# A change to a kernel

A Trainium2 kernel in raw Bass. Each change is traced through the code before it is run; then its result is given, and at the end why.

## The inputs

From the reference program:

~~~python
kernel_name = 'mk_vit_tower_cls_d1_tok_img768_r4_8ad60f'
~~~

The reference program's inputs, by name, type and shape:

~~~text
x: float32 [64, 3, 224, 224]
cls_tok: float32 [1, 1, 192]
L0_tok_W: float32 [192, 768]
L0_tok_b: float32 [192]
L0_attn_W_in: float32 [192, 768]
L0_attn_conv_w: float32 [4, 384, 384]
L0_attn_conv_b: float32 [384]
L0_attn_W_x: float32 [384, 32]
L0_attn_W_dt: float32 [384, 384]
L0_attn_b_dt: float32 [384]
L0_attn_A_log: float32 [384, 16]
L0_attn_D: float32 [384]
L0_attn_W_out: float32 [384, 192]
L0_attn_gamma: float32 [192]
L0_attn_beta: float32 [192]
L0_ffn_switch_w: float32 [192, 8]
L0_ffn_switch_b: float32 [8]
L0_ffn_w1: float32 [8, 192, 768]
L0_ffn_b1: float32 [8, 768]
L0_ffn_w2: float32 [8, 768, 192]
L0_ffn_b2: float32 [8, 192]
~~~

## The kernel

This version passes the check below. Parts that the changes do not touch are left out, as marked.

~~~python
from contextlib import ExitStack
import concourse.bass as bass
from concourse import mybir
F32 = mybir.dt.float32
I32 = mybir.dt.int32
BF16 = mybir.dt.bfloat16
U32 = mybir.dt.uint32
ALU = mybir.AluOpType
ACT = mybir.ActivationFunctionType
AX = mybir.AxisListType
ds = bass.ds
P = 128
IMAGES = 64
PAIRS = IMAGES // 2
PATCHES = 196
L = PATCHES + 1
TOK = IMAGES * L
N2 = 2 * L
H0 = 99
HSTEP = L - H0
DIM = 192
DLO = DIM - P
PD = 768
KP = PD // P
INNER = 384
MB = INNER // P
NS = 16
# ... lines 28 to 33 left out
COLS = 2 * IMAGES
# ... lines 35 to 44 left out
FOLDED = range(6)
SUMS = NS - len(FOLDED)
C_ON_POOL = (0, 2, 4, 6, 8, 10)
C_ON_DVE = tuple(s for s in range(NS) if s not in C_ON_POOL)
PIECES = (0, 2, 3)
POOL_SET = 8 + 2 * GRING
def need(eng, sem, count):
    if not isinstance(count, int) or count > 0:
        eng.wait_ge(sem, count)
def sums_until(s):
    return s + 1 - sum(1 for k in FOLDED if 2 * k <= s)
def build(nc, x, cls_tok, tok_w, tok_b, w_inx, w_zlo, w_zhi, conv_w, conv_b, w_x, w_dt, b_dt, a_log, d_skip, w_out, gamma,
# ... lines 57 to 60 left out
    with ExitStack() as ctx:
        def sb(name, shape, dt=F32):
            return ctx.enter_context(nc.sbuf_tensor(name, shape, dt))
        def sem(name):
            return ctx.enter_context(nc.semaphore(name))
        ident = sb("ident", [P, P])
        wtok = sb("wtok", [P, KP, DIM])
        v_lo = sb("v_lo", [P, TAPS, INNER])
        v_hi = sb("v_hi", [P, 2, INNER])
        wz_lo = sb("wz_lo", [P, INNER])
        wz_hi = sb("wz_hi", [DLO, INNER])
        wx = sb("wx", [P, MB, 4, 2 * NS])
        pick = sb("pick", [P, 2 * NS, P], BF16)
        wdt = sb("wdt", [P, MB, INNER])
        wout = sb("wout", [P, MB, DIM])
# ... lines 76 to 81 stand in the diff
        bet = sb("bet", [H0, DIM])
        sww_lo = sb("sww_lo", [P, E])
        sww_hi = sb("sww_hi", [DLO, E])
# ... lines 85 to 91 stand in the diff
            for k in shape:
                n *= k
            v = arena[0:parts, at[0]:at[0] + n]
            at[0] += n + n % 2
            if len(shape) == 2:
                v = v.rearrange("p (a b) -> p a b", a=shape[0])
            elif len(shape) == 3:
                v = v.rearrange("p (a b c) -> p a b c", a=shape[0], b=shape[1])
            elif len(shape) == 4:
                v = v.rearrange("p (a b c d) -> p a b c d", a=shape[0], b=shape[1], c=shape[2])
            return v
        patches = carve(P, KP, 2, L)
# ... lines 104 to 108 left out
        xz = [carve(P, 2 * MB, N2) for _ in range(2)]
        spv = carve(P, MB, N2)
        spe = carve(P, MB, N2)
        spl = carve(P, MB, N2)
        spt = carve(P, MB, N2)
        delta = [carve(P, MB, N2) for _ in range(2)]
        du = [carve(P, MB, N2) for _ in range(2)]
        bcf = carve(P, N2)
        c_copy = [carve(P, N2) for _ in C_ON_POOL]
        bc3 = [carve(P, L).bitcast(BF16) for _ in range(2)]
        y = carve(P, MB, N2)
        decay = [carve(P, MB, 2, L) for _ in range(A_BUFS)]
        hb_at = at[0]
        hb = [carve(P, MB, N2) for _ in range(B_BUFS)]
        rows = [carve(H0, 4, 2 * DIM) for _ in range(2)]
        h2_lo = carve(P, 4, H0)
        h2_hi = carve(DLO, 4, H0)
# ... lines 126 to 129 left out
        raw_taps = arena[:, hb_at:hb_at + TAPS * MB * INNER].rearrange("p (t k n) -> p t k n", t=TAPS, k=MB)
        raw_win = y.rearrange("p a b -> p (a b)")[:, 0:MB * DIM].rearrange("p (k n) -> p k n", k=MB)
        a_end = at[0]
        at[0] = 0
# ... lines 134 to 151 left out
        before = carve(H0, H0)
# ... lines 153 to 170 left out
        ggate = [carve(P, 2, 2) for _ in range(GRING)]
        wp = [carve(P, FF + KF * DIM + KF) for _ in range(2)]
        w1h = [carve(DLO, FF) for _ in range(2)]
        b2r = [carve(P, DIM) for _ in range(2)]
        g_lo = [carve(P, TS) for _ in range(2)]
        g_hi = [carve(DLO, TS) for _ in range(2)]
# ... lines 177 to 183 stand in the diff
        ps_k = pb[5:7]
        ps_t = pb[7]
        ps_g = pb[3:5]
        s_const = sem("consts_landed")
        s_taps = sem("raw_taps_landed")
        s_pool0 = sem("pool_consts_set")
# ... lines 190 to 196 left out
        s_tokmm = sem("tok_product_done")
        s_hres = sem("residual_copied")
        s_h = sem("h_ready")
# ... lines 200 to 207 left out
        s_gev = sem("front_product_copied")
        s_x = sem("x_ready")
        s_z = sem("z_ready")
        s_bcrest = sem("bc_rest_ready")
        s_bcmid = sem("bc_second_part_ready")
        s_bc3 = sem("bc_parts_ready")
        s_bb = sem("b_spread")
        s_cb = sem("c_spread")
        s_spa = sem("softplus_abs")
        s_spe = sem("softplus_exp")
# ... lines 218 to 224 stand in the diff
        s_bx = sem("bx_ready")
        s_scan = sem("scan_done")
        s_mul = sem("hc_ready")
        s_mulp = sem("hc_by_gpsimd_ready")
        s_cc = sem("c_copied")
        s_fold = sem("hc_folded")
        s_pow = [sem(f"deviation_ready{i}") for i in range(3)]
        s_onorm = sem("out_normalised")
        s_ysum = sem("state_sum_done")
        s_yev = sem("y_ready")
        s_ysz = sem("y_gated")
        s_opmm = sem("out_product_done")
# ... lines 237 to 283 left out
        BC, DT, Z = MB, MB + 1, 2 * MB + 1
        def bank(t):
            return ps_k[t - Z] if Z <= t < Z + 2 else ps_t
        def o_tile(c):
            return ps_k[c // 2][0:H0, (c % 2) * DIM:(c % 2 + 1) * DIM]
# ... lines 289 to 300 left out
        def _(sp):
            for dst, src in (
                (wtok[:, :, :], tok_w), (wz_lo[:, :], w_zlo), (wz_hi[:, :], w_zhi), (wdt[:, :, :], w_dt),
                (wout[:, :, :], w_out), (cb[:, :], conv_b), (bdt[:, :], b_dt), (dsk[:, :], d_skip), (neg_a[:, :, :], a_log),
                (tok_bias[:, 0, :], tok_b.partition_broadcast(H0)), (tok_bias[:, 1, :], tok_b.partition_broadcast(H0)),
# ... lines 306 to 308 left out
            ):
                sp.dma_start(dst, src).then_inc(s_const, 16)
# ... lines 311 to 313 left out
            sp.dma_start(tok_bias[0:1, 0, :], cls_tok).then_inc(s_clsrow, 16)
            def load_patches(n):
                need(sp, s_tokmm, 2 * n)
                sp.dma_start(patches[:, :, :, 1:L], x[ds(n, 1)].rearrange("o p k b n -> (o p) k b n")
                             if not isinstance(n, int) else x[n]).then_inc(s_patch, 16)
            def store_rows(n, r):
                sp.wait_ge(s_rows, n + 1)
                t = rows_dram[ds(n * N2, N2), :].rearrange("(b t) d -> t b d", b=2)
# ... lines 322 to 334 left out
            with sp.Fori(4, PAIRS - 3, 2) as i:
                body(i, 0, True)
                body(i + 1, 1, True)
            body(PAIRS - 2, 0, False)
            body(PAIRS - 1, 1, False)
            store_rows(PAIRS - 1, 1)
# ... lines 341 to 365 left out
            for r in range(2):
                sp.wait_ge(s_stored[r], 16 * PAIRS)
# ... lines 368 to 370 left out
        def _(pool):
            pool.memset(ident[:, :], 0.0).then_inc(s_pool0, 1)
            pool.memset(minus_half[:, :], -0.5).then_inc(s_pool0, 1)
            pool.wait_ge(s_pool0, 2)
            pool.affine_select(out=ident[:, :], in_=ident[:, :], compare_op=ALU.not_equal, fill=1.0, base=0,
                               pattern=[[-1, P]], channel_multiplier=1).then_inc(s_pool0, 1)
            def rstd(n, which):
                s_in, mv, rs, nb, s_out = ((s_ve1, mv1, rs1, nb1, s_rs1), (s_ve2, mv2, rs2, nb2, s_rs2),
                                           (s_ve3, mv3, rs3, nb3, s_rs3))[which - 1]
                pool.wait_ge(s_in, n + 1)
                pool.tensor_tensor(rs[:, :], mv[:, :, 1], minus_half[0:H0, :], ALU.pow).then_inc(s_pow[which - 1], 1)
                pool.wait_ge(s_pow[which - 1], n + 1)
                pool.tensor_tensor(nb[:, :], mv[:, :, 0], rs[:, :], ALU.mult).then_inc(s_out, 1)
            def times_c(n, s):
                x = C_ON_POOL.index(s)
                pool.wait_ge(s_scan, NS * n + s + 1)
                pool.wait_ge(s_cc, len(C_ON_POOL) * n + x + 1)
# ... lines 388 to 393 stand in the diff
                a, b = hb[2 * k % B_BUFS], hb[(2 * k + 1) % B_BUFS]
                pool.tensor_tensor(b[:, :, :], a[:, :, :], b[:, :, :], ALU.add).then_inc(s_fold, 1)
            def apply_gamma(n, r):
                pool.wait_ge(s_onorm, n + 1)
                v = rows[r][:, :, 0:DIM]
                pool.tensor_tensor(v, v, gam[:, :].unsqueeze(1).to_broadcast([H0, 4, DIM]), ALU.mult).then_inc(s_gam, 1)
            def gate_y(n, r):
                pool.wait_ge(s_yev, MB * (n + 1))
                pool.wait_ge(s_z, n + 1)
                pool.tensor_tensor(y[:, :, :], y[:, :, :], xz[r][:, MB:2 * MB, :], ALU.mult).then_inc(s_ysz, 1)
            def add_beta(n):
                pool.wait_ge(s_hres, n + 1)
                pool.tensor_tensor(hres[:, :, :], hres[:, :, :], bet[:, :].unsqueeze(1).to_broadcast([H0, 4, DIM]),
                                   ALU.add).then_inc(s_hbeta, 1)
            def add_residual(n, r):
                pool.wait_ge(s_gam, n + 1)
# ... lines 410 to 417 stand in the diff
                pool.tensor_tensor(du[r][:, :, :], delta[r][:, :, :], xz[r][:, 0:MB, :], ALU.mult).then_inc(s_du, 1)
            def body(i, r, front, tokens):
                back = not isinstance(i, int) or i >= 1
                o = 1 - r
                for j in range(NS):
                    if back:
                        if j == 1:
                            gate_y(i - 1, o)
                        if j == 2:
                            add_beta(i - 1)
                        if j == 5:
                            rstd(i - 1, 2)
                        if j == 6:
                            apply_gamma(i - 1, o)
# ... lines 432 to 452 stand in the diff
                body(i, 0, True, True)
                body(i + 1, 1, True, True)
            body(PAIRS - 2, 0, True, False)
            body(PAIRS - 1, 1, False, False)
            n = PAIRS - 1
            gate_y(n, 1)
            add_beta(n)
            rstd(n, 2)
            apply_gamma(n, 1)
            add_residual(n, 1)
            rstd(n, 3)
            pool.wait_ge(s_stored[0], 16 * PAIRS)
            pool.wait_ge(s_stored[1], 16 * PAIRS)
            pool.wait_ge(s_lg, PAIRS)
# ... lines 467 to 531 left out
        def _(act):
# ... lines 533 to 535 left out
            act.activation(neg_a[:, :, :], neg_a[:, :, :], ACT.Copy, scale=-1.0).then_inc(s_nega, 1)
            def decays(n, r, s):
                b = s % A_BUFS
                if s == 0:
                    act.wait_ge(s_delta, n + 1)
                need(act, s_scan, NS * n + s - A_BUFS + 1)
                for m in range(MB):
# ... lines 543 to 548 stand in the diff
                act.activation(hres[:, :, :], h[r][:, :, :], ACT.Copy).then_inc(s_hres, 1)
            def normalise(n, dst, src, rs, nb, s_rs, s_out):
                act.wait_ge(s_rs, n + 1)
                for c in range(4):
                    ins = act.activation(dst(c), src(c), ACT.Identity, scale=rs[:, c:c + 1], bias=nb[:, c:c + 1])
                ins.then_inc(s_out, 1)
# ... lines 555 to 563 left out
            def copy_front_t(n, b):
# ... lines 565 to 567 left out
                act.activation(t_lo[:, b, 1:L + 1], ps_k[b][:, 0:L], ACT.Copy)
                act.activation(t_hi[0:DLO, b, 1:L + 1], ps_k[b][0:DLO, L:2 * L], ACT.Copy)
                act.activation(t_hi[DLO:P, b, 0:L], ps_k[b][0:DLO, L:2 * L], ACT.Copy).then_inc(s_trf_copied, 1)
            def copy_c(n, s):
                x = C_ON_POOL.index(s)
                act.wait_ge(s_cb, NS * n + s + 1)
                need(act, s_mulp, len(C_ON_POOL) * (n - 1) + x + 1)
                act.activation(c_copy[x], ps_c[:, 0:N2], ACT.Copy).then_inc(s_cc, 1)
            def copy_product(n, r, t):
                act.wait_ge(s_gmm, 10 * n + t + 1)
                src = bank(t)[:, 0:N2]
                if t < BC:
                    if t == 0:
                        need(act, s_yev, MB * (n - 1))
                        need(act, s_du, n - 1)
                    ins = act.activation(xz[r][:, t, :], src, ACT.Identity, bias=cb[:, t:t + 1])
                elif t == BC:
                    need(act, s_cb, NS * (n - 1))
                    need(act, s_bc3, n)
                    act.activation(bcf, src, ACT.Copy)
                    ins = act.activation(bc3[r], src, ACT.Copy)
                elif t < Z:
# ... lines 590 to 602 stand in the diff
            def silu_z(n, r):
                act.wait_ge(s_gev, 10 * (n + 1))
                act.activation(xz[r][:, MB:2 * MB, :], xz[r][:, MB:2 * MB, :], ACT.Silu).then_inc(s_z, 1)
            def softplus(n):
                act.wait_ge(s_gev, 10 * n + Z)
                act.activation(spe[:, :, :], spe[:, :, :], ACT.Exp, scale=-1.0).then_inc(s_spe, 1)
                act.wait_ge(s_spe, n + 1)
                act.activation(spl[:, :, :], spe[:, :, :], ACT.Ln, bias=1.0).then_inc(s_spl, 1)
            def copy_back_t(n, b):
# ... lines 612 to 614 left out
                act.activation(h2_lo[:, 2 * b:2 * b + 2, :], ps_t[:, 0:2 * H0], ACT.Copy)
                act.activation(h2_hi[:, 2 * b:2 * b + 2, :], ps_t[0:DLO, 2 * H0:4 * H0], ACT.Copy).then_inc(s_trb_copied, 1)
            def body(i, r, front, tokens):
                back = not isinstance(i, int) or i >= 1
                o = 1 - r
                n = i + 1
                for j in range(NS):
                    if j == 0:
                        copy_product(i, r, Z + 2)
                        if front:
                            copy_front_t(n, 0)
                            copy_front_t(n, 1)
                    if front:
                        for t in {2: (0,), 5: (1,), 7: (2,), 9: (BC,), 10: (DT,), 11: (DT + 1,), 12: (DT + 2,),
                                  14: (Z,), 15: (Z + 1,)}.get(j, ()):
# ... lines 630 to 641 stand in the diff
                        row_norm(i - 1, o)
                    if back and j == 13:
                        copy_back_t(i - 1, 0)
                    if back and j == 13:
                        copy_back_t(i - 1, 1)
                    if j in C_ON_POOL:
                        copy_c(i, j)
                    if j + LEAD < NS:
                        decays(i, r, j + LEAD)
                    elif front:
                        decays(n, o, j + LEAD - NS)
# ... lines 653 to 665 stand in the diff
                decays(0, 0, s)
            for i in range(4):
                body(i, i % 2, True, True)
            with act.Fori(4, PAIRS - 3, 2) as i:
                body(i, 0, True, True)
# ... lines 671 to 676 stand in the diff
            copy_back_t(PAIRS - 1, 1)
            act.wait_ge(s_exin, 1)
            act.activation(ex, ex, ACT.Exp).then_inc(s_exout, 1)
            def tile_copies(k, r):
                act.wait_ge(s_mtr, k + 1)
                need(act, s_m1, KF * (k - 1))
                act.activation(g_lo[r], ps_t[:, 0:TS], ACT.Copy)
                act.activation(g_hi[r], ps_t[0:DLO, TS:2 * TS], ACT.Copy).then_inc(s_mtc, 1)
            def gelus(k, r):
                b1 = wp[r][:, FF + KF * DIM:]
                need(act, s_m2, 2 * (k - 1))
                for f in range(KF):
                    act.wait_ge(s_m1, KF * k + f + 1)
                    act.activation(hid[r][:, f, :], (ps_y + ps_g[0:1])[f % 4][:, 0:TS], ACT.Gelu,
                                   bias=b1[:, f:f + 1]).then_inc(s_hid, 1)
# ... lines 692 to 702 left out
        def _(pe):
            pe.wait_ge(s_taps, 32)
            n = 0
            for k in range(TAPS):
                for lo, m in ((0, P), (P, DLO)):
# ... lines 708 to 713 left out
            VPROD = n
            def tok(n, b, first, last):
                if first == 0:
                    if b == 0:
                        pe.wait_ge(s_patch, 16 * (n + 1))
                    need(pe, s_trf_copied, 2 * n)
# ... lines 720 to 727 stand in the diff
                if b == 0:
                    pe.wait_ge(s_hn, n + 1)
                need(pe, s_gev, 10 * (n - 1) + Z + 1 + b)
                for f in (1, 0):
                    c = f * HSTEP
                    pe.transpose(ps_k[b][:, c:c + H0], hn[:, 2 * b + f, 0:P], ident[0:H0, 0:H0])
                    mm = pe.transpose(ps_k[b][0:DLO, L + c:L + c + H0], hn[:, 2 * b + f, P:DIM], ident[0:H0, 0:H0])
                mm.then_inc(s_trf, 1)
            def product(n, r, t, first=0, last=6):
                o = bank(t)
                if first == 0:
                    if t == 0:
                        pe.wait_ge(s_trf_copied, 2 * (n + 1))
                    if t == BC:
                        pe.wait_ge(s_x, n + 1)
                    if t in (Z, Z + 1):
                        need(pe, s_h, min(n + 2, PAIRS) if isinstance(n, int) else n + 2)
                    elif t == Z + 2:
                        need(pe, s_lg, n - 1)
                        pe.wait_ge(s_gev, 10 * n + Z)
                    else:
                        need(pe, s_gev, 10 * n + t)
                if t < BC:
                    c = slice(t * P, (t + 1) * P)
                    for k in range(first, last):
                        if k < TAPS:
                            mm = pe.matmul(o[:, 0:N2], v_lo[:, k, c], t_lo[:, :, k:k + L], start=(k == 0), stop=False)
                        else:
                            k2 = k - TAPS
                            mm = pe.matmul(o[:, 0:N2], v_hi[:, k2, c], t_hi[:, :, 2 * k2:2 * k2 + L], start=False,
                                           stop=(k2 == 1))
                elif t == BC:
                    for k in range(MB):
                        mm = pe.matmul(o[:, 0:N2], wx[:, k].rearrange("p c n -> p (c n)"), xz[r][:, k, :], start=(k == 0),
                                       stop=(k == MB - 1))
                elif t < Z:
                    for k in range(MB):
                        mm = pe.matmul(o[:, 0:N2], wdt[:, k, (t - DT) * P:(t - DT + 1) * P], xz[r][:, k, :],
                                       start=(k == 0), stop=(k == MB - 1))
                else:
                    c = slice((t - Z) * P, (t - Z + 1) * P)
                    pe.matmul(o[:, 0:N2], wz_lo[:, c], t_lo[:, :, 1:L + 1], start=True, stop=False)
                    mm = pe.matmul(o[:, 0:N2], wz_hi[:, c], t_hi[0:DLO, :, 1:L + 1], start=False, stop=True)
                if last == 6:
                    mm.then_inc(s_gmm, 1)
            def spread_b(n, r, s):
                if s == 0:
                    pe.wait_ge(s_bc3, n + 1)
                need(pe, s_bx, NS * n + s)
                pe.matmul(ps_b[:, 0:N2], pick[:, s, :], bc3[r], start=True, stop=True).then_inc(s_bb, 1)
            def spread_c(n, r, s):
                c_used(pe, n if s else n - 1, (s - 1) % NS)
                pe.matmul(ps_c[:, 0:N2], pick[:, NS + s, :], bc3[r], start=True, stop=True).then_inc(s_cb, 1)
            def state_sum(n, s):
                if sums_until(s) == 1:
                    need(pe, s_yev, MB * n)
                if s // 2 in FOLDED:
                    pe.wait_ge(s_fold, len(FOLDED) * n + s // 2 + 1)
                else:
                    c_applied(pe, n, s)
                for m in range(MB):
# ... lines 789 to 794 stand in the diff
                    if isinstance(n, int) and n >= PAIRS - 2:
                        pe.wait_ge(s_gev, 10 * PAIRS)
                        pe.wait_ge(s_onorm, n)
                    else:
                        pe.wait_ge(s_trf_copied, 2 * (n + 3))
                for f in range(2):
                    c = b * L + f * HSTEP
                    for k in range(MB):
                        mm = pe.matmul(ps_k[b][0:H0, f * DIM:(f + 1) * DIM], y[:, k, c:c + H0], wout[:, k, :],
                                       start=(k == 0), stop=(k == MB - 1))
                mm.then_inc(s_opmm, 1)
            def back_t(n, r, b):
                if b == 0:
                    pe.wait_ge(s_rows, n + 1)
                    pe.wait_ge(s_gev, min(10 * (n + 2) + Z, 10 * PAIRS) if isinstance(n, int) else 10 * (n + 2) + Z)
                need(pe, s_trb_copied, 2 * n + b)
                for f in range(2):
                    src = rows[r][:, 2 * b + f, DIM:2 * DIM]
                    pe.transpose(ps_t[:, f * H0:(f + 1) * H0], src[:, 0:P], ident[0:H0, 0:H0])
                    mm = pe.transpose(ps_t[0:DLO, (2 + f) * H0:(3 + f) * H0], src[:, P:DIM], ident[0:H0, 0:H0])
# ... lines 815 to 822 left out
            def body(i, r, front, tokens):
                back = not isinstance(i, int) or i >= 1
                o = 1 - r
                n = i + 1
                for j in range(NS):
                    if back and j == 2:
                        out_product(i - 1, 0)
                    if back and j == 3:
                        out_product(i - 1, 1)
                    if back and j == 14:
                        router(i - 1)
                    if front:
                        for args in {0: ((0, 0, 3),), 1: ((0, 3, 6),), 2: ((1, 0, 1),), 3: ((1, 1, 2),), 4: ((1, 2, 6),),
                                     5: ((2, 0, 3),), 6: ((2, 3, 6),), 8: ((BC,),), 9: ((DT,),), 10: ((DT + 1,),),
                                     11: ((DT + 2,),), 13: ((Z,),), 14: ((Z + 1,),), 15: ((Z + 2,),)}.get(j, ()):
                            product(n, o, *args)
                    if tokens:
# ... lines 840 to 842 left out
                    if back and j == 12:
                        back_t(i - 1, o, 0)
                    if back and j == 13:
                        back_t(i - 1, o, 1)
                    if tokens and j == 15:
                        front_t(i + 2, 0)
                        front_t(i + 2, 1)
                    if j + 2 < NS:
                        spread_b(i, r, j + 2)
                    elif front:
                        spread_b(n, o, j + 2 - NS)
                    if j + 1 < NS:
                        spread_c(i, r, j + 1)
                    elif front:
                        spread_c(n, o, 0)
                    if j >= 2 and j % 2 == 0 and j // 2 - 1 in FOLDED:
# ... lines 859 to 864 stand in the diff
            pe.wait_ge(s_vcopy, VPROD + 2)
            tok(0, 0, 0, 2 * KP)
            tok(0, 1, 0, 2 * KP)
            front_t(0, 0)
            front_t(0, 1)
            tok(1, 0, 0, 2 * KP)
            tok(1, 1, 0, 2 * KP)
# ... lines 872 to 880 left out
            with pe.Fori(4, PAIRS - 3, 2) as i:
                body(i, 0, True, True)
                body(i + 1, 1, True, True)
            body(PAIRS - 2, 0, True, False)
            body(PAIRS - 1, 1, False, False)
            n = PAIRS - 1
# ... lines 887 to 891 left out
            def rank(src):
                for half in range(2):
                    v = src.rearrange("p e c -> p (e c)")[:, half * 512:(half + 1) * 512]
                    pe.matmul(ps_k[half][0:H0, :], before, v, start=True, stop=True)
                    mm = pe.matmul(ps_g[half][0:H0, :], every, v, start=True, stop=True)
                mm.then_inc(s_ranked, 1)
            pe.wait_ge(s_pool0, 3 + POOL_SET + 2)
            pe.wait_ge(s_lg, PAIRS)
            pe.wait_ge(s_ohr, 1)
            rank(oh)
            with pe.Fori(0, BISECT, 1) as t:
                pe.wait_ge(s_cnt, t + 1)
                pe.matmul(ps_y[0][0:H0, 0:E], every, cnt, start=True, stop=True).then_inc(s_bis, 1)
            pe.wait_ge(s_cnt, BISECT + 1)
            pe.matmul(ps_y[0][0:H0, 0:E], every, cnt, start=True, stop=True).then_inc(s_bis, 1)
            pe.wait_ge(s_tie, 1)
            rank(sel)
            def tile_t(k, g):
                pe.wait_ge(s_gat[g], 64 * ((k - g) // GRING + 1) if isinstance(k, int) else 64 // GRING * (k - g) + 64)
                need(pe, s_mtc, k)
                for f in range(2):
                    pe.transpose(ps_t[:, f * P:(f + 1) * P], grow[g][:, f, DIM:DIM + P], ident[:, :])
                    mm = pe.transpose(ps_t[0:DLO, TS + f * P:TS + (f + 1) * P], grow[g][:, f, DIM + P:2 * DIM], ident[:, :])
                mm.then_inc(s_mtr, 1)
            def hidden(k, r):
                pe.wait_ge(s_w[r], 48 * ((k - r) // 2 + 1) if isinstance(k, int) else 24 * (k - r) + 48)
                pe.wait_ge(s_mtc, k + 1)
                for f in range(KF):
                    o = (ps_y + ps_g[0:1])[f % 4][:, 0:TS]
                    need(pe, s_hid, KF * k + f - 3)
                    c = slice(f * P, (f + 1) * P)
                    pe.matmul(o, wp[r][:, c], g_lo[r], start=True, stop=False)
                    pe.matmul(o, w1h[r][:, c], g_hi[r], start=False, stop=True).then_inc(s_m1, 1)
            def expert_out(k, r):
                w2 = wp[r][:, FF:FF + KF * DIM].rearrange("p (f d) -> p f d", f=KF)
                need(pe, s_mbias, k)
                for f in range(2):
                    for c in range(KF):
                        if f == 0:
                            pe.wait_ge(s_hid, KF * k + c + 1)
                        mm = pe.matmul(ps_k[f][:, 0:DIM], hid[r][:, c, f * P:(f + 1) * P], w2[:, c, :], start=(c == 0),
# ... lines 933 to 947 left out
        def _(dve):
# ... lines 949 to 951 left out
            for b in range(A_BUFS):
                ins = dve.memset(decay[b][:, :, :, 0:1], 0.0)
            ins.then_inc(s_dve0, 1)
            n = 0
            for k in range(TAPS):
# ... lines 957 to 960 left out
                o = v_hi[0:DLO, k // 2, :] if k % 2 == 0 else v_hi[DLO:P, k // 2, :]
                dve.tensor_copy(o, ps_g[n % 2][0:DLO, 0:INNER]).then_inc(s_vcopy, 1)
                n += 1
            dve.wait_ge(s_const, 16 * CONSTS)
            dve.wait_ge(s_clsrow, 16)
            dve.memset(rows[0][:, :, :], 0.0).then_inc(s_vcopy, 1)
            dve.memset(rows[1][:, :, :], 0.0).then_inc(s_vcopy, 1)
            dve.memset(pick[:, :, :], 0.0).then_inc(s_pick, 1)
            dve.wait_ge(s_pool0, 3)
# ... lines 970 to 984 stand in the diff
                for c in range(4):
                    ins = dve.bn_stats(st[:, c, :], src(c))
                ins.then_inc(s_st, 1)
                dve.wait_ge(s_clsrow, 16)
                dve.wait_ge(s_st, n + 1)
                for c in range(4):
                    ins = dve.bn_aggr(mv[:, c, :], st[:, c, :])
                ins.then_inc(s_mv, 1)
                dve.wait_ge(s_mv, n + 1)
# ... lines 994 to 1000 stand in the diff
                    dve.wait_ge(s_du, n + 1)
                dve.wait_ge(s_bb, NS * n + s + 1)
                u, m = (s - B_BUFS, n) if s >= B_BUFS else (s - B_BUFS + NS, n - 1)
                if u % 2 == 0 and u // 2 in FOLDED:
                    need(dve, s_fold, len(FOLDED) * m + u // 2 + 1)
                else:
                    need(dve, s_ysum, SUMS * m + sums_until(u))
                dve.tensor_tensor(hb[s % B_BUFS][:, :, :], du[r][:, :, :],
                                  ps_b[:, 0:N2].unsqueeze(1).to_broadcast([P, MB, N2]), ALU.mult).then_inc(s_bx, 1)
            def scan(n, s):
                b, a = s % B_BUFS, s % A_BUFS
                dve.wait_ge(s_a, NS * n + s + 1)
                dve.wait_ge(s_bx, NS * n + s + 1)
                v = hb[b].rearrange("p m t -> p (m t)")
                dve.tensor_tensor_scan(v, decay[a].rearrange("p m b t -> p (m b t)"), v, 0.0, ALU.mult,
                                       ALU.add).then_inc(s_scan, 1)
            def times_c(n, s):
                dve.wait_ge(s_scan, NS * n + s + 1)
# ... lines 1019 to 1041 stand in the diff
            def row_stats(n, r):
                stats(n, lambda c: rows[r][:, c, 0:DIM], st3, mv3, s_h2, s_st3, s_mv3, s_ve3)
            def take_logits(n):
                dve.wait_ge(s_lgmm, n + 1)
                dve.tensor_tensor(logits[:, ds(4 * n, 4), :], ps_t[0:H0, 0:4 * E].rearrange("p (c e) -> p c e", c=4),
                                  swb[:, :].unsqueeze(1).to_broadcast([H0, 4, E]), ALU.add).then_inc(s_lg, 1)
            def softplus_t(n):
# ... lines 1049 to 1064 stand in the diff
                for j in range(NS):
                    scan(i, j)
                    if j + 1 < NS:
                        bx(i, r, j + 1)
                    elif front:
                        bx(i + 1, o, 0)
# ... lines 1071 to 1079 stand in the diff
                            row_stats(i - 1, o)
# ... lines 1081 to 1100 stand in the diff
            with dve.Fori(4, PAIRS - 3, 2) as i:
                body(i, 0, True, True)
                body(i + 1, 1, True, True)
# ... lines 1104 to 1111 stand in the diff
            steps = [0]
            def link(ins):
                steps[0] += 1
                ins.then_inc(s_d, 1)
                dve.wait_ge(s_d, steps[0])
            def by_column(v):
                return v.unsqueeze(1).to_broadcast([H0, E, COLS])
            def by_expert(v):
                return v.unsqueeze(2).to_broadcast([H0, E, COLS])
            def last(v):
                return v.unsqueeze(2).to_broadcast([H0, COLS, E])
            dve.wait_ge(s_stored[0], 16 * PAIRS)
            dve.wait_ge(s_stored[1], 16 * PAIRS)
            dve.wait_ge(s_pool0, 3 + POOL_SET + 2)
            dve.wait_ge(s_lg, PAIRS)
            link(dve.tensor_reduce(exv, logits[:, :, :], AX.X, ALU.max))
            dve.tensor_tensor(ex, logits[:, :, :], last(exv), ALU.subtract).then_inc(s_exin, 1)
            dve.wait_ge(s_exout, 1)
            link(dve.tensor_reduce(exv, ex, AX.X, ALU.max))
            link(dve.tensor_reduce(rsum, ex, AX.X, ALU.add))
            link(dve.reciprocal(rsum, rsum))
            link(dve.tensor_tensor(prob, exv, rsum, ALU.mult))
            sel_c = sel.rearrange("p e c -> p (e c)").rearrange("p (c e) -> p c e", e=E)
            link(dve.tensor_tensor(sel_c, ex, last(exv), ALU.is_ge))
            link(dve.tensor_tensor(sel_c, sel_c, weights8.unsqueeze(1).to_broadcast([H0, COLS, E]), ALU.mult))
            link(dve.tensor_reduce(vmax, sel_c, AX.X, ALU.max))
            link(dve.tensor_tensor(oh, sel_c.rearrange("p c e -> p e c"), by_column(vmax), ALU.is_equal))
            link(dve.tensor_tensor(oh, oh, by_column(valid), ALU.mult))
            dve.tensor_tensor(member, oh, by_column(prob), ALU.mult).then_inc(s_ohr, 1)
            def ranks(times):
                dve.wait_ge(s_ranked, times)
                for e in range(E):
                    c = (e % 4) * COLS
                    ins = dve.tensor_tensor_scan(tot[:, e, :], one_cols, ps_g[e // 4][0:H0, c:c + COLS], 0.0, ALU.mult,
                                                 ALU.add)
                link(ins)
                for half in range(2):
                    v = slice(half * 4, half * 4 + 4)
                    ins = dve.tensor_tensor(place[:, v, :], tot[:, v, :], ps_g[half][0:H0, :].rearrange(
                        "p (e c) -> p e c", e=4), ALU.subtract)
                link(ins)
                for half in range(2):
                    v = slice(half * 4, half * 4 + 4)
                    ins = dve.tensor_tensor(place[:, v, :], place[:, v, :], ps_k[half][0:H0, :].rearrange(
                        "p (e c) -> p e c", e=4), ALU.add)
                link(ins)
# ... lines 1158 to 1160 left out
            link(dve.tensor_scalar(n_e, n_e, float(TS - 1), None, ALU.add))
# ... lines 1162 to 1164 left out
            link(dve.tensor_tensor_scan(tile_end, one_cols[:, 0:E], tiles_e, 0.0, ALU.mult, ALU.add))
            link(dve.tensor_tensor(base_e, tile_end, tiles_e, ALU.subtract))
            link(dve.tensor_scalar(base_e, base_e, float(TS), None, ALU.mult))
            link(dve.tensor_tensor(place, place, by_expert(base_e), ALU.add))
            link(dve.tensor_tensor(place, place, oh, ALU.mult))
            link(dve.tensor_reduce(destf, place.rearrange("p e c -> p c e"), AX.X, ALU.add))
# ... lines 1171 to 1175 left out
            link(dve.scalar_tensor_tensor(out=destf, in0=destf, scalar=float(SC), in1=vmax, op0=ALU.mult, op1=ALU.add))
            link(dve.tensor_scalar(vmax, valid, -65536.0, 65536.0, ALU.mult, ALU.add))
            link(dve.tensor_tensor(destf, destf, vmax, ALU.add))
            link(dve.tensor_copy(desti, destf))
            link(dve.tensor_tensor(tile_cmp, tile_no.unsqueeze(2).to_broadcast([1, TILES, E]),
                                   tile_end[0:1, :].unsqueeze(1).to_broadcast([1, TILES, E]), ALU.is_ge))
            link(dve.tensor_reduce(tile_no, tile_cmp, AX.X, ALU.add))
# ... lines 1183 to 1196 left out
            def halve(t):
                c = [base + PER * t]
                def chain(ins):
                    c[0] = c[0] + 1
                    ins.then_inc(s_d, 1)
                    dve.wait_ge(s_d, c[0])
                chain(dve.tensor_tensor(mid_t, lo_t, hi_t, ALU.add))
                chain(dve.tensor_scalar(mid_t, mid_t, 0.5, None, ALU.mult))
                chain(dve.tensor_tensor(sel, member, by_expert(mid_t), ALU.is_ge))
                dve.tensor_reduce(cnt, sel, AX.X, ALU.add).then_inc(s_cnt, 1)
                dve.wait_ge(s_bis, t + 1)
                total = ps_y[0][0:H0, 0:E]
                dve.scalar_tensor_tensor(out=lo_c, in0=total, scalar=float(CAP), in1=mid_t, op0=ALU.is_ge, op1=ALU.mult)
                chain(dve.scalar_tensor_tensor(out=hi_c, in0=total, scalar=float(CAP), in1=mid_t, op0=ALU.is_ge,
                                               op1=ALU.add))
# ... lines 1212 to 1223 left out
            dve.tensor_reduce(cnt, sel, AX.X, ALU.add).then_inc(s_cnt, 1)
            dve.wait_ge(s_bis, BISECT + 1)
            link(dve.tensor_scalar(room, ps_y[0][0:H0, 0:E], -1.0, float(CAP), ALU.mult, ALU.add))
            link(dve.tensor_tensor(sel, member, by_expert(lo_t), ALU.is_equal))
            dve.tensor_tensor(sel, sel, oh, ALU.mult).then_inc(s_tie, 1)
            ranks(2)
            link(dve.tensor_tensor(place, place, by_expert(room), ALU.is_lt))
            link(dve.tensor_tensor(place, place, sel, ALU.mult))
            link(dve.tensor_tensor(sel, member, by_expert(lo_t), ALU.is_gt))
            link(dve.tensor_tensor(place, place, sel, ALU.add))
            link(dve.tensor_reduce(vmax, place.rearrange("p e c -> p c e"), AX.X, ALU.add))
            link(dve.tensor_tensor(gates[:, :, 0], prob, vmax, ALU.mult))
            link(dve.tensor_scalar(vmax, vmax, -1.0, 1.0, ALU.mult, ALU.add))
            dve.tensor_tensor(gates[:, :, 1], prob, vmax, ALU.mult).then_inc(s_gate, 1)
# ... lines 1238 to 1244 left out
            def kept_input(k, g, r):
                dve.wait_ge(s_gat[g], 64 * ((k - g) // GRING + 1) if isinstance(k, int) else 64 // GRING * (k - g) + 64)
                for f in range(2):
                    ins = dve.scalar_tensor_tensor(out=mt[r][:, f, :], in0=grow[g][:, f, DIM:2 * DIM],
                                                   scalar=ggate[g][:, f, 1:2], in1=grow[g][:, f, 0:DIM], op0=ALU.mult,
                                                   op1=ALU.add)
                ins.then_inc(s_keepx, 1)
            def finish(k, g, r):
# ... lines 1253 to 1255 left out
                for f in range(2):
                    dve.wait_ge(s_m2, 2 * k + f + 1)
                    ins = dve.tensor_tensor(mo[r][:, f, :], ps_k[f][:, 0:DIM], b2r[r], ALU.add)
                ins.then_inc(s_mbias, 1)
                dve.wait_ge(s_mbias, k + 1)
                dve.wait_ge(s_keepx, k + 1)
                for f in range(2):
                    ins = dve.scalar_tensor_tensor(out=mo[r][:, f, :], in0=mo[r][:, f, :], scalar=ggate[g][:, f, 0:1],
                                                   in1=mt[r][:, f, :], op0=ALU.mult, op1=ALU.add)
                ins.then_inc(s_mo[g], 1)
# ... lines 1266 to 1280 left out
def kernel(x, cls_tok, L0_tok_W, L0_tok_b, L0_attn_W_in, L0_attn_conv_w, L0_attn_conv_b, L0_attn_W_x, L0_attn_W_dt,
# ... lines 1282 to 1299 left out
    xt = a(x).reshape(PAIRS, 2, 3, side, 16, side, 16).transpose(0, 2, 4, 6, 1, 3, 5)
    xt = xt.reshape(PAIRS, KP, P, 2, PATCHES).transpose(0, 2, 1, 3, 4)
    arrays = {
        "x": xt,
        "cls_tok": a(cls_tok).reshape(1, DIM),
        "tok_w": blocks(a(L0_tok_W).T, KP),
# ... lines 1306 to 1332 left out
~~~

## The check

Each version is built for the chip and then run in the instruction-level simulator with its race detector on. The run must end, and the outputs must be finite and agree with the reference within bounds. A version can fail by a data race, a semaphore race, a deadlock, NaN or inf, wrong values, a read of memory that it has not written, or a refusal by the build. The simulator fills memory that was never written with NaN and refuses most reads of bytes that still belong to an earlier tile.

## Change 1, to the kernel above

~~~diff
--- before.py
+++ after.py
@@ -76,6 +76,7 @@
         cb = sb("cb", [P, MB])
         bdt = sb("bdt", [P, MB])
         dsk = sb("dsk", [P, MB])
+        skip_diag = sb("skip_diag", [P, MB, P])
         neg_a = sb("neg_a", [P, MB, NS])
         tok_bias = sb("tok_bias", [H0, 2, DIM])
         gam = sb("gam", [H0, DIM])
@@ -85,7 +86,7 @@
         swb = sb("swb", [H0, E])
         minus_half = sb("minus_half", [P, 4])
         logits = sb("logits", [H0, COLS, E])
-        arena = sb("arena", [P, 42500])
+        arena = sb("arena", [P, 38200])
         at = [0]
         def carve(parts, *shape):
             n = 1
@@ -177,7 +178,7 @@
         hid = [carve(P, KF, TS) for _ in range(2)]
         mo = [carve(P, 2, DIM) for _ in range(2)]
         mt = [carve(P, 2, DIM) for _ in range(2)]
-        assert max(a_end, at[0]) <= 42500, (a_end, at[0])
+        assert max(a_end, at[0]) <= 38200, (a_end, at[0])
         pb = [ctx.enter_context(nc.psum_tensor(f"bank{i}", [P, 512], F32)) for i in range(8)]
         ps_y = pb[0:3]
         ps_b, ps_c = pb[3:5]
@@ -218,7 +219,7 @@
         s_spt = sem("softplus_rounded")
         s_spc = sem("softplus_rest")
         s_spl = sem("softplus_ln")
-        s_spd = sem("softplus_sum")
+        s_spd = sem("softplus_e_added")
         s_delta = sem("delta_ready")
         s_du = sem("du_ready")
         s_a = sem("decay_ready")
@@ -388,6 +389,14 @@
                 v = hb[s % B_BUFS]
                 pool.tensor_tensor(v[:, :, :], v[:, :, :], c_copy[x].unsqueeze(1).to_broadcast([P, MB, N2]),
                                    ALU.mult).then_inc(s_mulp, 1)
+            def split_bc(n, r, step):
+                half, last = slice(DLO, P), slice(P - 2 * NS, P)
+                if step == 0:
+                    pool.wait_ge(s_gev, 10 * n + BC + 1)
+                    pool.tensor_tensor(bcf[half], bcf[half], bc3[r][half], ALU.subtract).then_inc(s_bcrest, 1)
+                else:
+                    pool.wait_ge(s_bcmid, n + 1)
+                    pool.tensor_tensor(bc3[r][last], bcf[last], bc3[r][last], ALU.subtract).then_inc(s_bc3, 1)
             def fold(n, k):
                 c_applied(pool, n, 2 * k)
                 c_applied(pool, n, 2 * k + 1)
@@ -410,8 +419,11 @@
                 pool.wait_ge(s_hbeta, n + 1)
                 pool.tensor_tensor(rows[r][:, :, 0:DIM], rows[r][:, :, 0:DIM], hres[:, :, :], ALU.add).then_inc(s_h2, 1)
             def softplus_rest(n):
+                pool.wait_ge(s_spe, n + 1)
+                pool.tensor_tensor(spv[:, :, :], spv[:, :, :], spe[:, :, :], ALU.add).then_inc(s_spd, 1)
                 pool.wait_ge(s_spt, n + 1)
-                pool.tensor_tensor(spt[:, :, :], spe[:, :, :], spt[:, :, :], ALU.subtract).then_inc(s_spc, 1)
+                pool.wait_ge(s_spd, n + 1)
+                pool.tensor_tensor(spv[:, :, :], spv[:, :, :], spt[:, :, :], ALU.subtract).then_inc(s_spc, 1)
             def make_du(n, r):
                 pool.wait_ge(s_delta, n + 1)
                 need(pool, s_bx, NS * (n - 1))
@@ -432,21 +444,25 @@
                             add_residual(i - 1, o)
                         if j == 8:
                             rstd(i - 1, 3)
+                    if front and j in (9, 12):
+                        split_bc(i + 1, o, j // 12)
                     if front and j == 13:
                         softplus_rest(i + 1)
                     if j in C_ON_POOL:
                         times_c(i, j)
+                    if front and j == 13:
+                        make_du(i + 1, o)
                     if tokens and j == 13:
                         rstd(i + 2, 1)
-                    if front and j == 13:
-                        make_du(i + 1, o)
                     if j % 2 and j // 2 in FOLDED:
                         fold(i, j // 2)
             pool.wait_ge(s_dve0, CLEAR)
             rstd(0, 1)
-            rstd(1, 1)
+            for step in range(2):
+                split_bc(0, 0, step)
             softplus_rest(0)
             make_du(0, 0)
+            rstd(1, 1)
             for i in range(4):
                 body(i, i % 2, True, True)
             with pool.Fori(4, PAIRS - 3, 2) as i:
@@ -543,6 +559,18 @@
                     d = delta[r][:, m, :].rearrange("p (b t) -> p b t", b=2)[:, :, 1:L]
                     ins = act.activation(decay[b][:, m, :, 1:L], d, ACT.Exp, scale=neg_a[:, m, s:s + 1])
                 ins.then_inc(s_a, 1)
+            def take_y(n):
+                act.wait_ge(s_ysum, SUMS * (n + 1))
+                need(act, s_opmm, 2 * n)
+                for m in range(MB):
+                    act.activation(y[:, m, :], ps_y[m][:, 0:N2], ACT.Copy).then_inc(s_yev, 1)
+            def embed(n, r, b):
+                need(act, s_hres, n - 1)
+                act.wait_ge(s_tokmm, 2 * n + b + 1)
+                ins = act.activation(h[r][:, 2 * b:2 * b + 2, :], ps_k[b][0:H0, 0:2 * DIM].rearrange(
+                    "p (f d) -> p f d", f=2), ACT.Copy)
+                if b:
+                    ins.then_inc(s_h, 1)
             def copy_residual(n, r):
                 need(act, s_h2, n)
                 act.wait_ge(s_h, n + 1)
@@ -590,13 +618,16 @@
                     m = t - DT
                     if m == 0:
                         need(act, s_delta, n)
-                    act.activation(spv[:, m, :], src, ACT.Identity, bias=bdt[:, m:m + 1])
+                    act.activation(spv[:, m, :], src, ACT.Relu, bias=bdt[:, m:m + 1])
                     ins = act.activation(spe[:, m, :], src, ACT.Abs, bias=bdt[:, m:m + 1])
                 else:
                     if t == Z:
                         need(act, s_ysz, n - 1)
                     ins = act.activation(xz[r][:, MB + t - Z, :], src, ACT.Copy)
                 ins.then_inc(s_gev, 1)
+            def middle_bc(n, r):
+                act.wait_ge(s_bcrest, n + 1)
+                act.activation(bc3[r][DLO:P], bcf[DLO:P], ACT.Copy).then_inc(s_bcmid, 1)
             def silu_x(n, r):
                 act.wait_ge(s_gev, 10 * n + BC)
                 act.activation(xz[r][:, 0:MB, :], xz[r][:, 0:MB, :], ACT.Silu).then_inc(s_x, 1)
@@ -630,12 +661,18 @@
                             copy_product(n, o, t)
                         if j == 7:
                             silu_x(n, o)
+                        if j == 11:
+                            middle_bc(n, o)
                         if j == 12:
                             softplus(n)
+                    if tokens and j in (11, 12):
+                        embed(i + 2, r, j - 11)
                     if j == 7:
                         silu_z(i, r)
                     if j == 9:
                         copy_residual(i, r)
+                    if back and j == 1:
+                        take_y(i - 1)
                     if back and j == 6:
                         out_norm(i - 1, o)
                     if back and j == 9:
@@ -653,13 +690,18 @@
                     if tokens and j == 14:
                         front_norm(i + 2, r)
             act.wait_ge(s_dve0, CLEAR)
+            embed(0, 0, 0)
+            embed(0, 0, 1)
             front_norm(0, 0)
             copy_front_t(0, 0)
             copy_front_t(0, 1)
+            embed(1, 1, 0)
+            embed(1, 1, 1)
             for t in range(Z + 2):
                 if t == BC:
                     silu_x(0, 0)
                 copy_product(0, 0, t)
+            middle_bc(0, 0)
             softplus(0)
             front_norm(1, 1)
             for s in range(LEAD):
@@ -671,6 +713,7 @@
                 body(i + 1, 1, True, True)
             body(PAIRS - 2, 0, True, False)
             body(PAIRS - 1, 1, False, False)
+            take_y(PAIRS - 1)
             out_norm(PAIRS - 1, 1)
             row_norm(PAIRS - 1, 1)
             copy_back_t(PAIRS - 1, 0)
@@ -720,8 +763,11 @@
                     need(pe, s_onorm, n - 2)
                 for a in range(first, last):
                     f, c = a // KP, a % KP
+                    if c == 0:
+                        pe.matmul(ps_k[b][0:H0, f * DIM:(f + 1) * DIM], ident[0:H0, 0:H0], tok_bias[:, f, :], start=True,
+                                  stop=False)
                     mm = pe.matmul(ps_k[b][0:H0, f * DIM:(f + 1) * DIM], patches[:, c, b, f * HSTEP:f * HSTEP + H0],
-                                   wtok[:, c, :], start=(c == 0), stop=(c == KP - 1))
+                                   wtok[:, c, :], start=False, stop=(c == KP - 1))
                 if last == 2 * KP:
                     mm.then_inc(s_tokmm, 1)
             def front_t(n, b):
@@ -789,6 +835,9 @@
                     mm = pe.matmul(ps_y[m][:, 0:N2], ident[:, :], hb[s % B_BUFS][:, m, :], start=(sums_until(s) == 1),
                                    stop=(s == NS - 1))
                 mm.then_inc(s_ysum, 1)
+            def skip_term(r):
+                for m in range(MB):
+                    pe.matmul(ps_y[m][:, 0:N2], skip_diag[:, m, :], xz[r][:, m, :], start=False, stop=False)
             def out_product(n, b):
                 if b == 0:
                     pe.wait_ge(s_ysz, n + 1)
@@ -859,6 +908,8 @@
                         state_sum(i, j - 1)
                     if j // 2 not in FOLDED:
                         state_sum(i, j)
+                    if j == 13:
+                        skip_term(r)
             pe.wait_ge(s_const, 16 * CONSTS)
             pe.wait_ge(s_pool0, 3)
             pe.wait_ge(s_dve0, CLEAR)
@@ -970,15 +1021,10 @@
             dve.wait_ge(s_pick, 1)
             for q in PIECES:
                 v = slice(q * 2 * NS, (q + 1) * 2 * NS)
-                ins = dve.tensor_copy(pick[v, :, :], ident[v, v].unsqueeze(2).to_broadcast([2 * NS, 2 * NS, P]))
+                dve.tensor_copy(pick[v, :, :], ident[v, v].unsqueeze(2).to_broadcast([2 * NS, 2 * NS, P]))
+            for m in range(MB):
+                ins = dve.tensor_scalar(skip_diag[:, m, :], ident[:, :], dsk[:, m:m + 1], None, ALU.mult)
             ins.then_inc(s_dve0, 1)
-            def embed(n, r):
-                need(dve, s_hres, n - 1)
-                for b in range(2):
-                    dve.wait_ge(s_tokmm, 2 * n + b + 1)
-                    ins = dve.tensor_tensor(h[r][:, 2 * b:2 * b + 2, :], ps_k[b][0:H0, 0:2 * DIM].rearrange(
-                        "p (f d) -> p f d", f=2), tok_bias[:, :, :], ALU.add)
-                ins.then_inc(s_h, 1)
             def stats(n, src, st, mv, s_in, s_st, s_mv, s_ve):
                 if s_in is not None:
                     dve.wait_ge(s_in, n + 1)
@@ -994,7 +1040,6 @@
                 dve.tensor_scalar(mv[:, :, 0], mv[:, :, 0], -1.0, None, ALU.mult)
                 dve.tensor_scalar(mv[:, :, 1], mv[:, :, 1], EPS, None, ALU.add).then_inc(s_ve, 1)
             def front_stats(n, r):
-                embed(n, r)
                 stats(n, lambda c: h[r][:, c, :], st1, mv1, s_h, s_st1, s_mv1, s_ve1)
             def bx(n, r, s):
                 if s == 0:
@@ -1019,23 +1064,6 @@
                 dve.wait_ge(s_cb, NS * n + s + 1)
                 dve.tensor_tensor(hb[s % B_BUFS][:, :, :], hb[s % B_BUFS][:, :, :],
                                   ps_c[:, 0:N2].unsqueeze(1).to_broadcast([P, MB, N2]), ALU.mult).then_inc(s_mul, 1)
-            def split_bc(n, r, step):
-                half, last = slice(DLO, P), slice(P - 2 * NS, P)
-                if step == 0:
-                    dve.wait_ge(s_gev, 10 * n + BC + 1)
-                    dve.tensor_tensor(bcf[half], bcf[half], bc3[r][half], ALU.subtract).then_inc(s_bcrest, 1)
-                elif step == 1:
-                    dve.wait_ge(s_bcrest, n + 1)
-                    dve.tensor_copy(bc3[r][half], bcf[half]).then_inc(s_bcmid, 1)
-                else:
-                    dve.wait_ge(s_bcmid, n + 1)
-                    dve.tensor_tensor(bc3[r][last], bcf[last], bc3[r][last], ALU.subtract).then_inc(s_bc3, 1)
-            def take_y(n, r, m):
-                dve.wait_ge(s_ysum, SUMS * (n + 1))
-                if m == 0:
-                    need(dve, s_opmm, 2 * n)
-                dve.scalar_tensor_tensor(out=y[:, m, :], in0=xz[r][:, m, :], scalar=dsk[:, m:m + 1],
-                                         in1=ps_y[m][:, 0:N2], op0=ALU.mult, op1=ALU.add).then_inc(s_yev, 1)
             def out_stats(n):
                 dve.wait_ge(s_opmm, 2 * (n + 1))
                 stats(n, o_tile, st2, mv2, None, s_st2, s_mv2, s_ve2)
@@ -1049,16 +1077,11 @@
                 dve.wait_ge(s_spe, n + 1)
                 need(dve, s_delta, n)
                 dve.tensor_scalar(spt[:, :, :], spe[:, :, :], 1.0, -1.0, ALU.add, ALU.add).then_inc(s_spt, 1)
-            def softplus_sum(n, r):
+            def make_delta(n, r):
                 dve.wait_ge(s_spl, n + 1)
-                dve.scalar_tensor_tensor(out=spv[:, :, :].rearrange("p a b -> p (a b)"),
-                                         in0=spv[:, :, :].rearrange("p a b -> p (a b)"), scalar=0.0,
-                                         in1=spl[:, :, :].rearrange("p a b -> p (a b)"), op0=ALU.max,
-                                         op1=ALU.add).then_inc(s_spd, 1)
-                dve.wait_ge(s_spd, n + 1)
                 dve.wait_ge(s_spc, n + 1)
                 need(dve, s_a, NS * (n - 1))
-                dve.tensor_tensor(delta[r][:, :, :], spv[:, :, :], spt[:, :, :], ALU.add).then_inc(s_delta, 1)
+                dve.tensor_tensor(delta[r][:, :, :], spv[:, :, :], spl[:, :, :], ALU.add).then_inc(s_delta, 1)
             def body(i, r, front, tokens):
                 back = not isinstance(i, int) or i >= 1
                 o = 1 - r
@@ -1071,9 +1094,6 @@
                     if j in C_ON_DVE:
                         times_c(i, j)
                     if back:
-                        if j == 0:
-                            for m in range(MB):
-                                take_y(i - 1, o, m)
                         if j == 4:
                             out_stats(i - 1)
                         if j == 7:
@@ -1081,20 +1101,16 @@
                         if j == 14:
                             take_logits(i - 1)
                     if front:
-                        if 9 <= j < 12:
-                            split_bc(i + 1, o, j - 9)
                         if j == 12:
                             softplus_t(i + 1)
                         if j == 13:
-                            softplus_sum(i + 1, o)
-                    if tokens and j == 12:
+                            make_delta(i + 1, o)
+                    if tokens and j == 13:
                         front_stats(i + 2, r)
             front_stats(0, 0)
             front_stats(1, 1)
-            for step in range(3):
-                split_bc(0, 0, step)
             softplus_t(0)
-            softplus_sum(0, 0)
+            make_delta(0, 0)
             bx(0, 0, 0)
             for i in range(4):
                 body(i, i % 2, True, True)
@@ -1104,8 +1120,6 @@
             body(PAIRS - 2, 0, True, False)
             body(PAIRS - 1, 1, False, False)
             n = PAIRS - 1
-            for m in range(MB):
-                take_y(n, 1, m)
             out_stats(n)
             row_stats(n, 1)
             take_logits(n)
~~~

### Trace

1. The hunks in order.
- New tensor `skip_diag` [128, 3, 128] F32, 1536 B per partition; `arena` and its assert go from 42500 to 38200.
- `s_spd` is renamed.
- Pool gains `split_bc` steps 0 and 1 (`bcf`, `bc3`, `s_gev`, `s_bcrest`, `s_bcmid`, `s_bc3`), called at j=9 and j=12. `softplus_rest` now works in `spv` (`s_spe`, `s_spd`, `s_spt`, `s_spc`). `make_du` moves before `rstd(.,1)`.
- ACT gains `take_y` (j=1; `ps_y`, `y`, `s_yev`), `embed` (j=11, 12; `ps_k`, `h`, `s_h`) and `middle_bc` (j=11). `spv` is written by Relu.
- PE `tok` seeds `ps_k[b]` with `ident` times `tok_bias`; `skip_term` at j=13 adds into `ps_y`.
- DVE builds `skip_diag`, loses `embed`, `split_bc`, `take_y`; `softplus_sum` becomes `make_delta`; `front_stats` moves to j=13.

2. Space. The arena shrinks by 17200 B and 1536 B are added. The carves at lines 104 to 108 and 126 to 176 are partly left out, so the assert against 38200 cannot be summed.

3. Softplus values. Old: max(v,0) + spl + (e − t). New: relu(v) + e − t, then + spl: the same sum. Pool's add reads `spv` after `s_spe >= n+1`, which follows `act.wait_ge(s_gev, 10 * n + Z)`. ACT's Ln only reads `spe` beside it. The next write of `spv` and `spe` waits `need(act, s_delta, n)`, and `make_delta` waits on `s_spc`, behind both pool instructions. `spt` is rewritten after `need(dve, s_delta, n)`. Each buffer has its wait.

4. Does the Relu write of `spv` for m=2 get covered? `s_gev` rides on the Abs after it. The Trainium skill, page "PSUM — Partial Sum Buffer", calls the ScalarE queue strict FIFO and says an attached update fires on completion of its instruction; the pair is unchanged in shape from the Identity version, and only the function and first reader differ. The reader is behind `s_gev` through `s_spe`.

5. `tok`. For f=0 the identity matmul has start=True on columns 0:192, six matmuls accumulate; f=1 starts on 192:384 only after f=0's group has ended, so clearing the bank's bits harms no open group. `tok_bias` row 0 arrives under `s_clsrow`; PE waits `s_vcopy >= VPROD + 2`, and those two memsets follow `dve.wait_ge(s_clsrow, 16)`. Operands are SBUF F32, K=99. Ordered.

6. `skip_term(r)`. In body(i), `state_sum(i,1)` at j=2 has `sums_until(1) = 2 − 1 = 1`, so start=True; stop comes at s=15. The skip matmul at j=13 lies inside the group on the same columns and adds diag(dsk)·x. It reads `xz[r][:, 0:3]` after PE's `s_x >= i+1` wait in `product(i, ., BC)`. The next write, `copy_product(i+2, r, 0)`, waits `s_yev >= 3(i+1)`, from `take_y(i)` behind `s_ysum >= 10(i+1)`; matmuls complete in program order. `skip_diag` is covered by `s_dve0`, still one increment, assuming `CLEAR` (left out) counts it.

7. `take_y` on ACT. `y` is rewritten after `need(act, s_opmm, 2 * n)`. In ACT body(i), `take_y(i−1)` at j=1 precedes `copy_product(i+1, o, 0)` at j=2, which needs `s_yev >= 3i`: met by its own queue. PE's `state_sum(i,1)` waits for the same count before reusing `ps_y`.

8. `embed`. For n=2, body(0): j=11 waits `s_tokmm >= 5`, j=12 waits 6 and raises `s_h` to 3. `s_hres >= 1` comes from `copy_residual(0)` at j=9. PE's `product(1, ., Z)` at j=13 waits `s_h >= 3` before writing `ps_k[0]`. Old readers of `h[r]` (pair n−2) precede `copy_residual(n−2)` via `front_norm`. The placement of `tok` (lines 840 to 842) is left out.

9. Prologue deadlock? ACT runs `embed(0)`, `front_norm(0)`, `copy_front_t(0,·)`, `embed(1)`; PE's `tok(1,b)` needs `s_trf_copied >= 2`, raised before `embed(1)`. Pool: `rstd(0,1)`, split step 0 (`s_gev >= 4`), step 1 waits `s_bcmid >= 1`. ACT's `middle_bc(0,0)` follows `copy_product` t=0..8; t=7 needs PE's `s_h >= 2`, already raised. None of these needs `s_bc3 >= 1` (`need(act, s_bc3, 0)` is empty). DVE's `front_stats(1,1)` precedes `softplus_t(0)`, and pool's `rstd(1,1)` comes before ACT's need in `front_norm(1,1)` is final. Does `stats(1)` overwrite `mv1` while `rstd(0,1)` reads it? `s_h >= 2` comes from `embed(1,1,1)`, after ACT's `s_rs1 >= 1` wait. No cycle; PE lines 872 to 880 are left out.

10. Steady-state deadlock, body(i), n=i+1. Pool j=9 waits `s_gev >= 10n+4`: ACT j=9, after `copy_c(i,8)`, needing PE's BC product at j=8. PE j=8 is behind `fold(i,2)` (pool j=5); ACT j=9's `row_norm` comes later and needs pool j=8. Fine. `fold(i,4)` follows the split at pool j=9 and PE needs it at j=10, after BC. ACT j=11 `middle_bc` needs pool j=9. Pool j=12 waits for it, then `times_c` is not called at 12. `fold(i,5)` at j=11 needs DVE `times_c(i,11)`, needing `spread_c(i,11)` at PE j=10. PE j=14 `spread_b(n,0)` needs `s_bc3`: pool j=12.

11. Around j=13. DVE j=12 `softplus_t` needs ACT j=12 `softplus`, after DT+2 at PE j=11. DVE j=13: `make_delta` needs pool `softplus_rest` (j=13, `s_spt` from DVE j=12), then `front_stats(i+2)` needs `embed` at ACT j=12. Pool: `make_du` then `rstd(i+2,1)`, matching DVE's order. `scan(i,13)` needs `decays(i,13)`, issued at ACT j=13−`LEAD`, whose waits are earlier scans. DVE j=13 `times_c(i,13)` needs `spread_c` at PE j=12, before PE's `s_h` wait. No cycle shows.

12. `bcf` and `bc3` hazards. Pool step 0 writes `bcf[64:128]` after `s_gev >= 10n+4`, attached to the `bc3[r]` copy that follows the `bcf` copy on ACT. `middle_bc` writes `bc3[r][64:128]` after `s_bcrest`, so pool's read has completed. Step 1 on 96:128 waits `s_bcmid`. The next `bcf` write waits `need(act, s_bc3, n)`. PE reads `bc3[r]` after `s_bc3`.

13. Legality. Pool's operands are SBUF only, starts 64 and 96, equal for both inputs. They mix F32 and BF16, in step 1 with a BF16 output; the Trainium skill, page "GPSIMD Engine Reference", says the ordinary elementwise path computes in fp32, and does not say whether mixed dtypes are restricted. That stays an open build risk. ACT's rounding to BF16 is corrected by the third piece, computed against the stored value.

14. PSUM banks. ACT now reads `ps_y` and `ps_k` where DVE did. DVE's `out_stats(i−1)` reads `ps_k` at j=4; `embed(i+2)` follows `tok`, which waits `s_onorm >= n−2 = i`, behind those stats. `embed` b=0 reads bank 5 while PE writes bank 6. No shared bank at once.

15. Weighing. No printed line yields a race, cycle or wrong value. Open points: the arena assert, mixed dtypes on pool, and the unseen placement of `tok`. The riskiest new access is PE's unwaited read of `xz[r]` in `skip_term`, closed by `need(act, s_yev, MB * (n - 1))` behind `act.wait_ge(s_ysum, SUMS * (n + 1))`. The forecast is a pass.

Verdict before the run: it passes the check (chance of passing: 66 in 100).

### Result

The version failed with a data race.

~~~text
RaceCondition: Serialization hazard (Pool instruction with Q7 core 0 reading SBUF partitions 96-111 then Pool instruction with Q7 core 6 reading SBUF partitions 96-111): the earlier instruction is Pool instruction #12 and engine Pool is only synchronized with Pool instructions through #11 when the current instruction issues; two Q7 cores both reading, or both writing, the same 16 SBUF partitions at the same time can corrupt data and hang the Pool engine (seen on trn2 hardware). Make the Pool engine wait for the earlier instruction's completion before it issues the current one.
Earlier instruction:
I-343 :  PL TensorTensor wait:S[bc_second_part_ready]>=1 out=[dt.bfloat16@arena_set+7380756:[[76400, 32], [1, 394]]] in=[dt.float32@arena_set+3687620:[[38200, 32], [1, 394]], dt.bfloat16@arena_set+7380756:[[76400, 32], [1, 394]]] op=AluOpType.subtract  update:S[bc_parts_ready]++1
Current instruction:
I-345 :  PL TensorTensor wait:S[softplus_exp]>=1 out=[dt.float32@arena_set+10964:[[38200, 128], [1, 1182]]] in=[dt.float32@arena_set+10964:[[38200, 128], [1, 1182]], dt.float32@arena_set+12146:[[38200, 128], [1, 1182]]] op=AluOpType.add  update:S[softplus_e_added]++1
~~~

## Trying a fix

The message sets Pool instruction #12, step 1 of `split_bc`, against the add on `s_spd` in `softplus_rest`. The first starts at partition 96, so its Q7 core 0 reads 96-111; the second starts at 0, so core 6 reads them. Step 1's wait on `s_bcmid` orders only #11; the wait on `s_spe` does not include #12's `s_bc3`. Moving `split_bc` to Pool set this off. In the body both edges of both steps have the slip: step 0, start 64, follows `times_c(i, 8)` and precedes `fold(i, 4)`; step 1 follows `fold(i, 5)` and precedes `softplus_rest`. Pool must wait before each step for the last full-span instruction, `s_mulp` at 6i+5 or `s_fold` at 6i+6, and after each for `s_bcrest` or `s_bc3`. Waits beside the steps keep the work on Pool and its order.

~~~diff
--- before.py
+++ after.py
@@ -395,7 +395,9 @@
                     pool.wait_ge(s_gev, 10 * n + BC + 1)
                     pool.tensor_tensor(bcf[half], bcf[half], bc3[r][half], ALU.subtract).then_inc(s_bcrest, 1)
+                    pool.wait_ge(s_bcrest, n + 1)
                 else:
                     pool.wait_ge(s_bcmid, n + 1)
                     pool.tensor_tensor(bc3[r][last], bcf[last], bc3[r][last], ALU.subtract).then_inc(s_bc3, 1)
+                    pool.wait_ge(s_bc3, n + 1)
             def fold(n, k):
                 c_applied(pool, n, 2 * k)
@@ -446,4 +448,8 @@
                             rstd(i - 1, 3)
                     if front and j in (9, 12):
+                        if j == 9:
+                            pool.wait_ge(s_mulp, len(C_ON_POOL) * i + C_ON_POOL.index(8) + 1)
+                        else:
+                            pool.wait_ge(s_fold, len(FOLDED) * (i + 1))
                         split_bc(i + 1, o, j // 12)
                     if front and j == 13:
~~~

Every shift of Pool's start partition now has a completion wait on each side. In the prologue, `s_gev` puts `rstd(0, 1)` before step 0 through ACT's `s_rs1` wait. Each added wait names a count raised by Pool instructions already issued, so it adds no cycle, and no space is used. The counts are five products and six folds of pair i. What remains is a fault that the early stop hid, perhaps around the left-out placement of `tok`; none shows in the printed lines. Chance of passing: 85 in 100.

The patched version passed the check.

The run confirms that waits around both steps of `split_bc` satisfy the check with the subtractions still on Pool; the patched version was not run on a chip. The message had named only the boundary after step 1, so no run tested the body's other waits alone. The claim that `fold(i, 4)` was unordered behind step 0 rests on `c_applied`, which is left out, and so are the later Pool lines 467 to 531. The patch cures the fault. It gives up the overlap between Q7 cores at those boundaries. The prologue's wait on `s_bcrest` adds no order, since step 1's wait on `s_bcmid` already implies it.

## Why change 1 failed

The rule comes from the message: two Q7 cores must not both read, or both write, the same 16 partitions at once. Different tensors do not help. In the original kernel the subtractions ran on DVE, where the rule does not apply.

The Trainium skill, page "GPSIMD Engine Reference", warns that consecutive Pool instructions are no barrier between cores. The message reports the damage as seen on trn2 hardware; whether two cores meet depends on timing.

The trace in hindsight. Step 13 saw the deciding fact, "starts 64 and 96, equal for both inputs", and treated it only as operand legality. Step 12 checked `bcf` and `bc3` tensor by tensor, but no step asked what orders the next Pool instruction behind step 1 of `split_bc`. The trace assumed that Pool instructions on different tensors need no ordering.

In the failing version no printed Pool line waits on `s_bc3`, and these two subtractions were the only printed Pool instructions that start above partition 0. That was reason enough to test them against their neighbours.

Step 15, "No printed line yields a race", is therefore false. Two of its open points, the arena assert and mixed dtypes on Pool, did not stop the build. The counts in steps 2 and 6 to 11 hold on recount.

To carry over. When a change puts an instruction on Pool, look for Pool instructions before and after it that start at another partition, so that a different Q7 core reads, or writes, the same 16 partitions in both. Check that a wait on the earlier one's completion, direct or through another engine, or an explicit drain separates each such pair, even when they touch different tensors.
